# A change to a kernel

A Trainium2 kernel in raw Bass for eight cores. Each change is traced through the code before it is run; then its result is given, and at the end why.

## The inputs

From the reference program:

~~~python
kernel_name = 'mk_macaron_d1_jaxref_1024_c74e7c'
~~~

The reference program's inputs, by name, type and shape, before any split over the cores:

~~~text
L0_attn_x: float32 [8, 4096, 1024]
L0_attn_w: float32 [1024]
L0_attn_u: float32 [1024]
L0_attn_mix_k: float32 [1024]
L0_attn_mix_v: float32 [1024]
L0_attn_mix_r: float32 [1024]
L0_attn_Wk: float32 [1024, 1024]
L0_attn_Wv: float32 [1024, 1024]
L0_attn_Wr: float32 [1024, 1024]
L0_attn_Wo: float32 [1024, 1024]
L0_ffn_w_gate: float32 [4096, 1024]
L0_ffn_w_up: float32 [4096, 1024]
L0_ffn_w_down: float32 [1024, 4096]
~~~

## The kernel

This version passes the check below. Parts that the changes do not touch are left out, as marked.

~~~python
import contextlib
import numpy as np
import concourse.bass as bass
import concourse.mybir as mybir
from concourse.bass_utils import run_bass_kernel_spmd
F32 = mybir.dt.float32
BF16 = mybir.dt.bfloat16
F16 = mybir.dt.float16
F8 = mybir.dt.float8e4
ALU = mybir.AluOpType
ACT = mybir.ActivationFunctionType
AXX = mybir.AxisListType.X
P = 128
NEG = -1.0e30
RMAGIC = 12582912.0
HMAGIC = 1536.0
def _flat(t):
    return int(np.prod(t.shape[1:]))
def ap2(t, off, n, pcnt=P):
    return bass.AP(t, off, [[_flat(t), pcnt], [1, n]])
def ap3(t, off, d1, s1, d2, s2=1, pcnt=P):
    return bass.AP(t, off, [[_flat(t), pcnt], [s1, d1], [s2, d2]])
class Sig:
    def __init__(self, nc, ctx, name, table):
        self.sem = ctx.enter_context(nc.semaphore(name))
# ... lines 26 to 28 left out
    def tick(self, key=None, by=1):
        self.n += by
        if key is not None:
            self.at[key] = self.n
        return self.sem
    def val(self, key):
        return self.at[key] if self.whole else self.at.get(key, 1)
def build_pass(table, T, C, II):
    NCT = C // P
    TT = 512
    NSUB = TT // P
    NT = T // TT
    IW = 512
    NIW = II // IW
    NIC = II // P
    NST = NIW * NSUB
    ND = 8
    NJ = NIC // ND
    NW = 11
    NFIRST = 3
    UB = 4096
    XW = TT + 16
    KD = 4
    NSLOT = NCT + 2
    SLOT_FIRST = {0: 0, 1: 2, 2: 5, 3: 8, 4: 11, 5: 14, 6: 17, 7: 20, 8: 23, 9: 26}
    SLOT_LATER = {4: 0, 5: 5, 6: 10, 7: 15, 8: 20, 9: 24}
    nc = bass.Bass("TRN2", target_bir_lowering=False, dynamic_dma_scratch_size=1024)
    x_in = nc.dram_tensor("x", [T, C], F32, kind="ExternalInput").ap()
    out = nc.dram_tensor("out", [T, C], F32, kind="ExternalOutput").ap()
    wf_in = nc.dram_tensor("Wffn", [24, P, UB], F32, kind="ExternalInput").ap()
    wa_in = nc.dram_tensor("Watt", [16, P, UB // 2], F32, kind="ExternalInput").ap()
    prm_d = nc.dram_tensor("prm", [P, 5 * NCT], F32, kind="ExternalInput").ap()
    scr_f = nc.dram_tensor("scr_f", [24, P, UB], F8, kind="Internal").ap()
    scr_a = nc.dram_tensor("scr_a", [16, P, UB // 2], BF16, kind="Internal").ap()
    scr_x1 = nc.dram_tensor("scr_x1", [T, C], F32, kind="Internal").ap()
    scr_x2 = nc.dram_tensor("scr_x2", [T, C], F32, kind="Internal").ap()
    ctx = contextlib.ExitStack()
    with ctx:
        def sbt(name, shape, dt=F32):
            return ctx.enter_context(nc.sbuf_tensor(name, shape, dt))
        def sig(name):
            return Sig(nc, ctx, name, table)
        dv = sig("dve_done")
        ac = sig("act_done")
# ... lines 73 to 75 left out
        ch_in = [sig(f"chunk_landed{i}") for i in range(8)]
        q8_st = [sig(f"ternary_stored{i}") for i in range(2)]
        at_in = [sig(f"attn_chunk_landed{i}") for i in range(2)]
        at_st = [sig(f"attn_chunk_stored{i}") for i in range(2)]
        w_in = [sig(f"unit_landed{i}") for i in range(NW)]
        x_ld = sig("x_landed")
        x_st = sig("x_stored")
        xqT_in = [sig(f"xqT_landed{i}") for i in range(NSUB)]
        hqT_in = [sig(f"hqT_landed{i}") for i in range(NSUB)]
        xnT_in = [sig(f"xnT_landed{i}") for i in range(NSUB)]
        psA = ctx.enter_context(nc.psum_tensor("psA", [P, 8, 512], F32))
        def psum(bank, n, pcnt=P):
            return ap2(psA, bank * 512, n, pcnt)
# ... lines 89 to 93 left out
        ones = sbt("ones", [P, P])
        mhalf = sbt("mhalf", [P, NSUB])
        red = sbt("red", [P, 24])
        acc = sbt("acc", [P, 3])
        wmean = sbt("wmean", [P, 3])
        winv = sbt("winv", [P, 3])
        wk127 = sbt("wk127", [P, 3])
        magic = sbt("magic", [P, 1])
# ... lines 102 to 107 left out
        amax = sbt("amax", [P, NSUB])
        ainv = sbt("ainv", [P, NSUB])
        qs = sbt("qs", [P, NSUB])
        gsc = [sbt(f"gsc{f}", [P, NSUB]) for f in range(2)]
        usc = [sbt(f"usc{f}", [P, NSUB]) for f in range(2)]
        dsc = [sbt(f"dsc{f}", [P, NSUB]) for f in range(2)]
        hm = sbt("hm", [P, NSUB, NIW // 2 + 1])
        ha = sbt("ha", [P, NSUB])
        wkd = sbt("wkd", [P, 1])
        hs = sbt("hs", [P, NSUB])
        xs = sbt("xs", [P, NSUB, C])
        xqT = sbt("xqT", [P, NCT, TT], F16)
        sctx = contextlib.ExitStack()
        def sb0(name, shape, dt=F32):
            return sctx.enter_context(nc.sbuf_tensor(name, shape, dt))
        atf = [sb0(f"atf{i}", [P, UB // 2]) for i in range(2)]
        atb = [sb0(f"atb{i}", [P, UB // 2], BF16) for i in range(2)]
        sctx.close()
        kvr_sb = [sbt(nm, [P, NCT, TT], F16) for nm in ("k_sb", "v_sb", "sr_sb")]
        k_sb, v_sb, sr_sb = kvr_sb
        sctx = contextlib.ExitStack()
        wch = [sb0(f"wch{i}", [P, UB]) for i in range(8)]
        junk = sb0("junk", [P, UB], F16)
        qf = [sb0(f"qf{i}", [P, UB], F16) for i in range(2)]
        q8 = [sb0(f"q8{i}", [P, UB], F8) for i in range(2)]
        sctx.close()
        sctx = contextlib.ExitStack()
        ring = [sb0(f"ring{i}", [P, UB // 2], BF16) for i in range(NW)]
        ring8 = [r.bitcast(F8) for r in ring]
        hbuf = sb0("hbuf", [P, NSUB, II], F16)
        hqT = sb0("hqT", [P, NIC, TT], F16)
        gate = [sb0(f"gate{i}", [P, IW]) for i in range(4)]
        xnT = sb0("xnT", [P, NCT, XW], BF16)
        lrp = [sb0(f"lrp{i}", [P, NCT, TT], BF16) for i in range(2)]
        rwk = lrp[1]
        wctx = contextlib.ExitStack()
        def sb1(name, shape, dt=F32):
            return wctx.enter_context(nc.sbuf_tensor(name, shape, dt))
        ob = sb1("ob", [P, TT + 1])
        pb = sb1("pb", [P, TT + 1])
        qb = sb1("qb", [P, TT + 1])
# ... lines 149 to 153 left out
        wctx = contextlib.ExitStack()
        cen = [sb1(f"cen{i}", [P, C]) for i in range(NSUB)]
        xq = [sb1(f"xq{i}", [P, C], F16) for i in range(NSUB)]
# ... lines 157 to 159 left out
        units = []
# ... lines 161 to 171 left out
            if r >= 1:
                units += [("dn1", r - 1, k) for k in range(ND)]
        unit_no = {u: n for n, u in enumerate(units)}
        def unit_src(ph, k):
            if ph in ("gu0", "gu1"):
                return scr_f[(k % 2) * 8 + k // 2, :, :]
            if ph in ("dn0", "dn1"):
                return scr_f[16 + k, :, :]
            if ph == "kvr":
                return scr_a[k, :, :]
            return scr_a[12 + k, :, :]
        def x_rows(t, i):
            return bass.AP(t.tensor, i * TT * C, [[C, P], [P * C, NSUB], [1, C]])
        def sync_prog(e):
            e.dma_start(prm[:], prm_d[:, :]).then_inc(prm_in.tick("all", 16), 16)
            e.dma_start(xs[:], x_rows(x_in, 0)).then_inc(x_ld.tick(("lnx", 0), 16), 16)
            def chunk(m):
                e.dma_start(wch[m % 8][:], wf_in[m, :, :]).then_inc(ch_in[m % 8].tick(m, 16), 16)
            for m in range(8):
                chunk(m)
            for m in range(24):
                if m + 8 < 24:
                    e.wait_ge(dv.sem, dv.val(("t1", m)))
                    chunk(m + 8)
                e.wait_ge(dv.sem, dv.val(("tern", m)))
                e.dma_start(scr_f[m, :, :], q8[m % 2][:]).then_inc(q8_st[m % 2].tick(m, 16), 16)
            for i in range(2):
                e.wait_ge(q8_st[i].sem, q8_st[i].n)
            def cast_load(a):
                if a >= 2:
                    e.wait_ge(po.sem, po.val(("cast", a - 2)))
                e.dma_start(atf[a % 2][:], wa_in[a, :, :]).then_inc(at_in[a % 2].tick(a, 16), 16)
            def cast_store(a):
                e.wait_ge(po.sem, po.val(("cast", a)))
                e.dma_start(scr_a[a, :, :], atb[a % 2][:]).then_inc(at_st[a % 2].tick(a, 16), 16)
            def turn_xq(f, t):
                for sub in range(NSUB):
                    e.wait_ge(dv.sem, dv.val(("xq", f, t, sub)))
                    e.dma_start_transpose(ap3(xqT, sub * P, NCT, TT, P), xq[sub][:]
                                          ).then_inc(xqT_in[sub].tick((f, t), 16), 16)
            def turn_xn(t):
                for sub in range(NSUB):
                    e.wait_ge(dv.sem, dv.val(("xn", t, sub)))
                    e.dma_start_transpose(ap3(xnT, 16 + sub * P, NCT, XW, P), xn[sub][:]
                                          ).then_inc(xnT_in[sub].tick(t, 16), 16)
            def turn_hq(f, t, sub):
                e.wait_ge(dv.sem, dv.val(("hq", f, t, sub)))
                e.dma_start_transpose(ap3(hqT, sub * P, NIC, TT, P), ap2(hbuf, sub * II, II)
                                      ).then_inc(hqT_in[sub].tick((f, t), 16), 16)
            def after(ph, t, k):
                if ph in ("gu0", "gu1"):
                    f = int(ph == "gu1")
                    if k == 2 * NIW - 3:
                        turn_hq(f, t, 0)
# ... lines 226 to 231 left out
                    turn_xq(1, t - 1)
                if ph == "wo" and t == NT - 1 and k == 3:
                    turn_xq(1, t)
                if ph == "dn0" and t == 0 and k == ND - 1:
                    turn_xn(0)
                if ph == "gu1" and t + 1 < NT and k == 3:
                    turn_xn(t + 1)
                if ph == "kvr" and t + 1 < NT and k == 11:
                    turn_xq(0, t + 1)
                if ph == "gu0" and t == 0:
                    if k == 0:
                        cast_load(0)
                        cast_load(1)
                    cast_store(k)
                    if k + 2 < 16:
                        cast_load(k + 2)
                if ph == "gu0" and k == 1 and t >= 2:
                    e.wait_ge(dv.sem, dv.val(("dev", 1, t - 2, NSUB - 1)))
                    e.dma_start(x_rows(out, t - 2), xs[:]).then_inc(x_st.tick(("out", t - 2), 16), 16)
                if ph == "gu0" and k == 6 and t >= 1:
                    if t >= 2:
                        e.wait_ge(x_st.sem, x_st.val(("out", t - 2)))
                    else:
                        e.wait_ge(dv.sem, dv.val(("xread", 0, t)))
# ... lines 256 to 260 left out
                    e.wait_ge(dv.sem, dv.val(("xread", 1, t - 1)))
# ... lines 262 to 271 left out
                if ph == "dn1" and t < NT - 1 and k == 1:
                    if t + 2 < NT:
                        e.wait_ge(dv.sem, dv.val(("xread", 0, t + 2)))
# ... lines 275 to 277 left out
                    e.wait_ge(x_st.sem, x_st.val(("x2", t)))
                    e.dma_start(xs[:], x_rows(scr_x2, t)).then_inc(x_ld.tick(("d2", t), 16), 16)
                if ph == "dn1" and t == NT - 2 and k == ND - 1:
                    e.wait_ge(dv.sem, dv.val(("dev", 1, t, NSUB - 1)))
                    e.dma_start(x_rows(out, t), xs[:]).then_inc(x_st.tick(("out", t), 16), 16)
                    e.wait_ge(x_st.sem, x_st.val(("out", t)))
                    e.dma_start(xs[:], x_rows(scr_x1, t + 1)).then_inc(x_ld.tick(("wo", t + 1), 16), 16)
            e.wait_ge(dv.sem, dv.val("prep"))
            turn_xq(0, 0)
            for n, (ph, t, k) in enumerate(units):
                if n >= NW:
                    e.wait_ge(pe.sem, pe.val(("unit", n - NW)))
                    after(*units[n - NW])
                if ph in ("kvr", "wo") and t == 0:
                    a = k + (12 if ph == "wo" else 0)
                    e.wait_ge(at_st[a % 2].sem, at_st[a % 2].val(a))
                dst = ring[n % NW] if ph in ("kvr", "wo") else ring8[n % NW]
                e.dma_start(dst[:], unit_src(ph, k)).then_inc(w_in[n % NW].tick(n, 16), 16)
            for n in range(len(units) - NW, len(units)):
                e.wait_ge(pe.sem, pe.val(("unit", n)))
                after(*units[n])
            e.wait_ge(dv.sem, dv.val(("dev", 1, NT - 1, NSUB - 1)))
            e.dma_start(x_rows(out, NT - 1), xs[:]).then_inc(x_st.tick(("out", NT - 1), 16), 16)
            e.wait_ge(x_st.sem, x_st.val(("out", NT - 1)))
        def gpsimd_prog(e):
            def own():
                e.wait_ge(po.sem, po.n)
            e.memset(mhalf[:], -0.5).then_inc(po.tick(), 1)
            def root(key):
                e.wait_ge(dv.sem, dv.val(("var", key)))
                var = ap3(mv, 1, NSUB, 2, 1)
                e.tensor_scalar(ve[:], var, 1.0e-5, None, ALU.add).then_inc(po.tick(), 1)
                own()
                e.tensor_tensor(ry[:], ve[:], mhalf[:], ALU.pow).then_inc(po.tick(), 1)
                own()
                e.tensor_tensor(rt[:], ry[:], ry[:], ALU.mult).then_inc(po.tick(), 1)
                own()
                e.tensor_tensor(rt[:], rt[:], ve[:], ALU.mult).then_inc(po.tick(), 1)
                own()
                e.tensor_scalar(rt[:], rt[:], -0.5, 1.5, ALU.mult, ALU.add).then_inc(po.tick(), 1)
                own()
                e.tensor_tensor(rstd[:], ry[:], rt[:], ALU.mult).then_inc(po.tick(("rstd", key)), 1)
            root(("q", 0, 0))
            for a in range(16):
                e.wait_ge(at_in[a % 2].sem, at_in[a % 2].val(a))
                if a >= 2:
                    e.wait_ge(at_st[a % 2].sem, at_st[a % 2].val(a - 2))
                e.tensor_copy(atb[a % 2][:], atf[a % 2][:]).then_inc(po.tick(("cast", a)), 1)
            for r in range(NT + 1):
                if r >= 1:
                    root(("q", 1, r - 1))
                if r < NT:
# ... lines 330 to 332 left out
        def scalar_prog(e):
            def own():
                e.wait_ge(ac.sem, ac.n)
            e.wait_ge(prm_in.sem, prm_in.val("all"))
            e.activation(wneg[:], ap2(prm, 0, NCT), ACT.Exp).then_inc(ac.tick("wexp"), 1)
            def abs_sum(m):
                e.wait_ge(ch_in[m % 8].sem, ch_in[m % 8].val(m))
                own()
                e.activation(junk[:], wch[m % 8][:], ACT.Abs, accum_out=red[:, m:m + 1]
                             ).then_inc(ac.tick(("abs", m)), 1)
            for nb in range(0, 8, 2):
                abs_sum(nb)
            for m in range(24):
                if m % 8 == 0:
                    e.wait_ge(dv.sem, dv.val(("winv", m // 8)))
                if m % 2:
                    e.wait_ge(dv.sem, dv.val(("abs", m)))
                e.activation(wch[m % 8][:], wch[m % 8][:], ACT.Identity, bias=magic[:],
                             scale=winv[:, m // 8:m // 8 + 1]).then_inc(ac.tick(("scaled", m)), 1)
                if m < 16 and m % 8 in (2, 4, 6):
                    abs_sum(m + 6)
                if m < 16 and m % 8 == 7:
                    abs_sum(m + 7)
            gate_free = [0] * 4
            def wkv_slot(t, i):
                if i < NCT:
                    b = i % 2
                    e.wait_ge(dv.sem, dv.val(("A", t, i)))
                    e.activation(ap2(eb[b], 0, 4 * TT), ap2(eb[b], 0, 4 * TT), ACT.Exp
                                 ).then_inc(ac.tick(("ex", t, i)), 1)
                if 1 <= i <= NCT:
                    b = (i - 1) % 2
                    e.wait_ge(dv.sem, dv.val(("B", t, i - 1)))
                    e.activation(dn[b][:], dn[b][:], ACT.Ln).then_inc(ac.tick(), 1)
                    own()
                    e.activation(dn[b][:], dn[b][:], ACT.Exp, scale=-1.0
                                 ).then_inc(ac.tick(("rec", t, i - 1)), 1)
            def gu(f, t, side=None):
                for n in range(NST):
                    iw, sub = n // NSUB, n % NSUB
                    e.wait_ge(pe.sem, pe.val(("g", f, t, n)))
                    if gate_free[n % 4]:
                        e.wait_ge(dv.sem, gate_free[n % 4])
                    e.activation(gate[n % 4][:], psum(2 * (n % 4), IW), ACT.Silu,
                                 scale=gsc[f][:, sub:sub + 1]).then_inc(ac.tick(("gate", f, t, n)), 1)
                    gate_free[n % 4] = dv.val(("h", f, t, n))
                    if side is not None:
                        side(n)
            for r in range(NT + 1):
                s0 = KD if r >= 2 else 0
                starts = SLOT_LATER if r >= 2 else SLOT_FIRST
                def wkv_side(n):
                    for i in range(s0, NCT + 1):
                        if starts[i + 1] == n:
                            wkv_slot(r - 1, i)
                if r < NT:
                    gu(0, r, wkv_side if r >= 1 else None)
                else:
                    for i in range(s0, NCT + 1):
                        wkv_slot(r - 1, i)
                if r >= 1:
                    gu(1, r - 1)
                if r < NT:
                    for m in range(3):
                        for dch in range(NCT):
                            e.wait_ge(pe.sem, pe.val(("kvr", r, m, dch)))
                            e.activation(ap2(kvr_sb[m], dch * TT, TT), psum((m * NCT + dch) % 8, TT),
                                         ACT.Sigmoid if m == 2 else ACT.Copy
                                         ).then_inc(ac.tick(("kvr", r, m, dch)), 1)
                if 1 <= r < NT:
                    for i in range(KD):
                        wkv_slot(r, i)
        def vector_prog(e):
            def own():
                e.wait_ge(dv.sem, dv.n)
# ... lines 408 to 411 left out
            e.memset(stQ[:], 0.0).then_inc(dv.tick(), 1)
            e.wait_ge(ac.sem, ac.val("wexp"))
            e.tensor_scalar(wneg[:], wneg[:], -1.0, None, ALU.mult).then_inc(dv.tick(), 1)
            def abs_sum(m):
                e.wait_ge(ch_in[m % 8].sem, ch_in[m % 8].val(m))
                e.tensor_reduce(red[:, m:m + 1], wch[m % 8][:], AXX, ALU.add,
                                apply_absolute_value=True).then_inc(dv.tick(("abs", m)), 1)
            for nb in range(1, 8, 2):
                abs_sum(nb)
            for m in range(24):
                oi = m // 8
                if m % 8 == 0:
                    e.wait_ge(ac.sem, ac.val(("abs", m + 6)))
                    own()
                    e.tensor_reduce(acc[:, oi:oi + 1], red[:, m:m + 8], AXX, ALU.add
                                    ).then_inc(dv.tick(("acc", oi)), 1)
                    e.wait_ge(pe.sem, pe.val(("sum", oi)))
                    e.tensor_scalar(wmean[:, oi:oi + 1], psum(oi, 1), 1.0 / (C * II), 1.0e-5,
                                    ALU.mult, ALU.max).then_inc(dv.tick(), 1)
                    own()
                    e.reciprocal(winv[:, oi:oi + 1], wmean[:, oi:oi + 1]
                                 ).then_inc(dv.tick(("winv", oi)), 1)
                    if oi < 2:
                        e.tensor_scalar(wk127[:, oi:oi + 1], wmean[:, oi:oi + 1], 1.0 / 127.0, None,
                                        ALU.mult).then_inc(dv.tick(), 1)
                    else:
                        e.tensor_scalar(wkd[:], wmean[:, 2:3], 0.5, None, ALU.mult).then_inc(dv.tick(), 1)
                b = m % 2
                e.wait_ge(ac.sem, ac.val(("scaled", m)))
                e.tensor_scalar(qf[b][:], wch[m % 8][:], RMAGIC, 1.0, ALU.subtract, ALU.min
                                ).then_inc(dv.tick(("t1", m)), 1)
                own()
                if m >= 2:
                    e.wait_ge(q8_st[b].sem, q8_st[b].val(m - 2))
                e.tensor_scalar(q8[b][:], qf[b][:], -1.0, None, ALU.max, saturate=False
                                ).then_inc(dv.tick(("tern", m)), 1)
                if m < 16 and m % 8 in (3, 5, 7):
                    abs_sum(m + 6)
                if m < 16 and m % 8 == 7:
                    abs_sum(m + 8)
            for i in range(2):
                e.wait_ge(q8_st[i].sem, q8_st[i].n)
            e.memset(hm[:], 0.0).then_inc(dv.tick("prep"), 1)
            own()
            def stats(key):
                for sub in range(NSUB):
                    for j in range(2):
                        e.bn_stats(st6[:, sub, 6 * j:6 * j + 6], ap2(xs, sub * C + 512 * j, 512)
                                   ).then_inc(dv.tick(), 1)
                    yield
                own()
                for sub in range(NSUB):
                    e.bn_aggr(mv[:, sub, :], ap3(st6, sub * 12, 2, 6, 6)
                              ).then_inc(dv.tick(("var", key)), 1)
                yield
            def ln_quant(f, t):
                for _ in stats(("q", f, t)):
                    pass
                own()
                for sub in range(NSUB):
                    e.tensor_scalar(cen[sub][:], ap2(xs, sub * C, C), mv[:, sub, 0:1], None,
                                    ALU.subtract).then_inc(dv.tick(("xread", f, t)), 1)
                own()
                for sub in range(NSUB):
                    e.tensor_reduce(amax[:, sub:sub + 1], cen[sub][:], AXX, ALU.max,
                                    apply_absolute_value=True).then_inc(dv.tick(), 1)
                own()
                e.wait_ge(po.sem, po.val(("rstd", ("q", f, t))))
                e.tensor_tensor(amax[:], amax[:], rstd[:], ALU.mult).then_inc(dv.tick(), 1)
                own()
                e.tensor_scalar(amax[:], amax[:], 1.0e-5, None, ALU.max).then_inc(dv.tick(), 1)
                own()
                e.reciprocal(ainv[:], amax[:]).then_inc(dv.tick(), 1)
                e.tensor_scalar(gsc[f][:], amax[:], wk127[:, 0:1], None, ALU.mult).then_inc(dv.tick(), 1)
                e.tensor_scalar(usc[f][:], amax[:], wk127[:, 1:2], None, ALU.mult).then_inc(dv.tick(), 1)
                own()
                e.scalar_tensor_tensor(qs[:], ainv[:], 127.0, rstd[:], ALU.mult, ALU.mult
                                       ).then_inc(dv.tick(), 1)
                own()
                for sub in range(NSUB):
                    e.tensor_scalar(xq[sub][:], cen[sub][:], qs[:, sub:sub + 1], HMAGIC,
                                    ALU.mult, ALU.add).then_inc(dv.tick(), 1)
                    own()
                    e.tensor_scalar(xq[sub][:], xq[sub][:], HMAGIC, None, ALU.subtract
                                    ).then_inc(dv.tick(("xq", f, t, sub)), 1)
# ... lines 497 to 597 left out
                e.wait_ge(ac.sem, ac.val(("kvr", t, 2, NCT - 1)))
# ... lines 599 to 602 left out
            def wkv_slot(t, i):
                if i == 0:
                    wkv_begin(t)
                if i < NCT:
                    yield from wkv_A(t, i)
                if 1 <= i <= NCT:
                    yield from wkv_B(t, i - 1)
                if i >= 2:
                    yield from wkv_C(t, i - 2)
            def wkv(t, i0, i1):
                for i in range(i0, i1):
                    yield from wkv_slot(t, i)
            def wkv_paced(t, starts, pace):
                step = 0
                for i, at in starts.items():
                    while step < at:
                        yield
                        step += 1
                    k = 0
                    for _ in wkv_slot(t, i):
                        k += 1
                        if k % pace == 0:
                            yield
                            step += 1
# ... lines 627 to 648 left out
                    e.wait_ge(ac.sem, ac.val(("gate", f, t, n)))
# ... lines 650 to 670 left out
            def down_out(f, t):
                for sub in range(NSUB):
                    e.wait_ge(pe.sem, pe.val(("dn", f, t, sub)))
                    e.scalar_tensor_tensor(ap2(xs, sub * C, C), psum(2 * sub, C), dsc[f][:, sub:sub + 1],
                                           ap2(xs, sub * C, C), ALU.mult, ALU.add
                                           ).then_inc(dv.tick(("dev", f, t, sub)), 1)
            e.wait_ge(x_ld.sem, x_ld.val(("lnx", 0)))
            ln_quant(0, 0)
            for r in range(NT + 1):
                s0 = KD if r >= 2 else 0
                if r < NT:
                    gu(0, r, iter(()) if r == 0 else wkv_paced(r - 1, SLOT_FIRST, 3) if r == 1
                       else wkv_paced(r - 1, SLOT_LATER, 2), 1)
                else:
                    for _ in wkv(r - 1, s0, NSLOT):
                        pass
                if r >= 1:
                    e.wait_ge(x_ld.sem, x_ld.val(("wo", r - 1)))
                    for sub in range(NSUB):
                        e.wait_ge(pe.sem, pe.val(("wo", r - 1, sub)))
                        e.tensor_tensor(ap2(xs, sub * C, C), psum(2 * sub, C), ap2(xs, sub * C, C), ALU.add
                                        ).then_inc(dv.tick(("x2", r - 1, sub)), 1)
                    own()
                    ln_quant(1, r - 1)
                if r < NT:
                    if r:
                        e.wait_ge(x_ld.sem, x_ld.val(("d1", r)))
                    down_out(0, r)
                    own()
                if r >= 1:
# ... lines 701 to 705 left out
                    e.wait_ge(pe.sem, pe.val(("kvr", r, 0, NCT - 1)))
# ... lines 707 to 711 left out
                if r >= 1:
                    if r < NT:
                        for _ in wkv(r, 0, KD):
                            pass
                        e.wait_ge(x_ld.sem, x_ld.val(("d2", r - 1)))
                    down_out(1, r - 1)
        def tensor_prog(e):
            e.wait_ge(dv.sem, dv.val("ones"))
            for oi in range(3):
                e.wait_ge(dv.sem, dv.val(("acc", oi)))
                e.matmul(psum(oi, 1), ones[:], acc[:, oi:oi + 1], start=True, stop=True
                         ).then_inc(pe.tick(("sum", oi)), 1)
            dv_out = [0] * 8
            ac_out = [0] * 8
            def bank(b):
                if dv_out[b]:
                    e.wait_ge(dv.sem, dv_out[b])
                if ac_out[b]:
                    e.wait_ge(ac.sem, ac_out[b])
                dv_out[b] = ac_out[b] = 0
                return b
            def landed(u):
                n = unit_no[u]
                e.wait_ge(w_in[n % NW].sem, w_in[n % NW].val(n))
                return n % NW
            def used(u):
                pe.at[("unit", unit_no[u])] = pe.n
            def gu(f, t):
                ph = f"gu{f}"
                for iw in range(NIW):
                    for sub in range(NSUB):
                        n = iw * NSUB + sub
                        b = 2 * (n % 4)
                        if iw == 0:
                            e.wait_ge(xqT_in[sub].sem, xqT_in[sub].val((f, t)))
                        for j, nm_ in ((0, "g"), (1, "u")):
                            s = landed((ph, t, 2 * iw + j)) if sub == 0 else unit_no[(ph, t, 2 * iw + j)] % NW
                            bank(b + j)
                            for ct in range(NCT):
                                mm = e.matmul(psum(b + j, IW), ap2(xqT, ct * TT + sub * P, P),
                                              bass.AP(ring8[s], ct * IW, [[UB, P], [1, IW]]),
                                              start=(ct == 0), stop=(ct == NCT - 1))
                            mm.then_inc(pe.tick((nm_, f, t, n)), 1)
                            if sub == NSUB - 1:
                                used((ph, t, 2 * iw + j))
                        ac_out[b] = ac.val(("gate", f, t, n))
                        dv_out[b + 1] = dv.val(("h", f, t, n))
            def down(f, t):
                ph = f"dn{f}"
                def block(k, sub):
                    s = unit_no[(ph, t, k)] % NW
                    for j in range(NJ):
                        for cw in range(2):
                            mm = e.matmul(psum(2 * sub + cw, 512),
                                          ap2(hqT, (k * NJ + j) * TT + sub * P, P),
                                          bass.AP(ring8[s], j * C + cw * 512, [[UB, P], [1, 512]]),
                                          start=(k == 0 and j == 0), stop=(k == ND - 1 and j == NJ - 1))
                    mm.then_inc(pe.tick(("dn", f, t, sub)), 1)
                    if sub == NSUB - 1:
                        used((ph, t, k))
# ... lines 772 to 842 left out
def kernel(L0_attn_x, L0_attn_w, L0_attn_u, L0_attn_mix_k, L0_attn_mix_v,
# ... lines 844 to 846 left out
    B, T, C = x.shape
    II = int(L0_ffn_w_gate.shape[0])
    def rows_units(w):
        w = np.asarray(w, np.float32).reshape(8, 512, 8, 128)
        return w.transpose(0, 3, 2, 1).reshape(8, 128, 4096)
    def cols_units(w, n):
        w = np.asarray(w, np.float32).reshape(C, n, -1, 128)
        return w.transpose(1, 3, 2, 0).reshape(n, 128, -1)
    def proj_units(w):
        w = np.asarray(w, np.float32).reshape(4, 2, 128, 8, 128)
        return w.transpose(0, 4, 1, 3, 2).reshape(4, 128, 2048)
# ... lines 858 to 875 left out
~~~

## The check

Each version is built for the chip and then run in the instruction-level simulator with its race detector on. The run must end, and the outputs must be finite and agree with the reference within bounds. A version can fail by a data race, a semaphore race, a deadlock, NaN or inf, wrong values, a read of memory that it has not written, or a refusal by the build. The simulator fills memory that was never written with NaN and refuses most reads of bytes that still belong to an earlier tile.

## Change 1, to the kernel above

~~~diff
--- before.py
+++ after.py
@@ -45,11 +45,13 @@
     ND = 8
     NJ = NIC // ND
     NW = 11
+    NW0 = 5
     NFIRST = 3
     UB = 4096
     XW = TT + 16
     KD = 4
     NSLOT = NCT + 2
+    SUM_BANK = (0, 1, 6)
     SLOT_FIRST = {0: 0, 1: 2, 2: 5, 3: 8, 4: 11, 5: 14, 6: 17, 7: 20, 8: 23, 9: 26}
     SLOT_LATER = {4: 0, 5: 5, 6: 10, 7: 15, 8: 20, 9: 24}
     nc = bass.Bass("TRN2", target_bir_lowering=False, dynamic_dma_scratch_size=1024)
@@ -114,6 +116,7 @@
         hm = sbt("hm", [P, NSUB, NIW // 2 + 1])
         ha = sbt("ha", [P, NSUB])
         wkd = sbt("wkd", [P, 1])
+        prepd = sbt("prepd", [P, 1])
         hs = sbt("hs", [P, NSUB])
         xs = sbt("xs", [P, NSUB, C])
         xqT = sbt("xqT", [P, NCT, TT], F16)
@@ -123,26 +126,34 @@
         atf = [sb0(f"atf{i}", [P, UB // 2]) for i in range(2)]
         atb = [sb0(f"atb{i}", [P, UB // 2], BF16) for i in range(2)]
         sctx.close()
+        sctx = contextlib.ExitStack()
+        atw = sb0("atw", [P, UB])
+        junk = sb0("junk", [P, UB], F16)
+        sctx.close()
         kvr_sb = [sbt(nm, [P, NCT, TT], F16) for nm in ("k_sb", "v_sb", "sr_sb")]
         k_sb, v_sb, sr_sb = kvr_sb
         sctx = contextlib.ExitStack()
-        wch = [sb0(f"wch{i}", [P, UB]) for i in range(8)]
-        junk = sb0("junk", [P, UB], F16)
-        qf = [sb0(f"qf{i}", [P, UB], F16) for i in range(2)]
-        q8 = [sb0(f"q8{i}", [P, UB], F8) for i in range(2)]
-        sctx.close()
-        sctx = contextlib.ExitStack()
-        ring = [sb0(f"ring{i}", [P, UB // 2], BF16) for i in range(NW)]
+        ring = [sb0(f"ring{i}", [P, UB // 2], BF16) for i in range(NW0)]
+        gate = [sb0(f"gate{i}", [P, IW]) for i in range(4)]
+        lctx = contextlib.ExitStack()
+        cen0 = [lctx.enter_context(nc.sbuf_tensor(f"cen0{i}", [P, C], F32)) for i in range(NSUB)]
+        xq0 = [lctx.enter_context(nc.sbuf_tensor(f"xq0{i}", [P, C], F16)) for i in range(NSUB)]
+        lctx.close()
+        hbuf = sb0("hbuf", [P, NSUB, II], F16)
+        wctx = contextlib.ExitStack()
+        def sb1(name, shape, dt=F32):
+            return wctx.enter_context(nc.sbuf_tensor(name, shape, dt))
+        wch = [ap2(sb1(f"wch{i}", [P, UB]), 0, UB) for i in range(6)] + [ap2(atw, 0, UB), ap2(xs, 0, UB)]
+        qf = sb1("qf", [P, UB], F16)
+        q8 = [sb1(f"q8{i}", [P, UB], F8) for i in range(2)]
+        wctx.close()
+        ring += [sb0(f"ring{i}", [P, UB // 2], BF16) for i in range(NW0, NW)]
         ring8 = [r.bitcast(F8) for r in ring]
-        hbuf = sb0("hbuf", [P, NSUB, II], F16)
         hqT = sb0("hqT", [P, NIC, TT], F16)
-        gate = [sb0(f"gate{i}", [P, IW]) for i in range(4)]
         xnT = sb0("xnT", [P, NCT, XW], BF16)
         lrp = [sb0(f"lrp{i}", [P, NCT, TT], BF16) for i in range(2)]
         rwk = lrp[1]
         wctx = contextlib.ExitStack()
-        def sb1(name, shape, dt=F32):
-            return wctx.enter_context(nc.sbuf_tensor(name, shape, dt))
         ob = sb1("ob", [P, TT + 1])
         pb = sb1("pb", [P, TT + 1])
         qb = sb1("qb", [P, TT + 1])
@@ -172,6 +183,13 @@
             if r >= 1:
                 units += [("dn1", r - 1, k) for k in range(ND)]
         unit_no = {u: n for n, u in enumerate(units)}
+        N0 = 2 * NIW
+        def slot(n):
+            return n % NW0 if n < N0 else (5, 6, 7, 8, 9, 10, 1, 2, 3, 4, 0)[(n - N0) % NW]
+        def before(n):
+            if n < N0:
+                return n - NW0
+            return N0 - NW0 + n - N0 - (NW - NW0) if n < N0 + NW else n - NW
         def unit_src(ph, k):
             if ph in ("gu0", "gu1"):
                 return scr_f[(k % 2) * 8 + k // 2, :, :]
@@ -186,17 +204,10 @@
             e.dma_start(prm[:], prm_d[:, :]).then_inc(prm_in.tick("all", 16), 16)
             e.dma_start(xs[:], x_rows(x_in, 0)).then_inc(x_ld.tick(("lnx", 0), 16), 16)
             def chunk(m):
-                e.dma_start(wch[m % 8][:], wf_in[m, :, :]).then_inc(ch_in[m % 8].tick(m, 16), 16)
-            for m in range(8):
-                chunk(m)
-            for m in range(24):
-                if m + 8 < 24:
-                    e.wait_ge(dv.sem, dv.val(("t1", m)))
-                    chunk(m + 8)
+                e.dma_start(wch[m % 8], wf_in[m, :, :]).then_inc(ch_in[m % 8].tick(m, 16), 16)
+            def ternary_store(m):
                 e.wait_ge(dv.sem, dv.val(("tern", m)))
                 e.dma_start(scr_f[m, :, :], q8[m % 2][:]).then_inc(q8_st[m % 2].tick(m, 16), 16)
-            for i in range(2):
-                e.wait_ge(q8_st[i].sem, q8_st[i].n)
             def cast_load(a):
                 if a >= 2:
                     e.wait_ge(po.sem, po.val(("cast", a - 2)))
@@ -204,10 +215,10 @@
             def cast_store(a):
                 e.wait_ge(po.sem, po.val(("cast", a)))
                 e.dma_start(scr_a[a, :, :], atb[a % 2][:]).then_inc(at_st[a % 2].tick(a, 16), 16)
-            def turn_xq(f, t):
+            def turn_xq(f, t, src=xq):
                 for sub in range(NSUB):
                     e.wait_ge(dv.sem, dv.val(("xq", f, t, sub)))
-                    e.dma_start_transpose(ap3(xqT, sub * P, NCT, TT, P), xq[sub][:]
+                    e.dma_start_transpose(ap3(xqT, sub * P, NCT, TT, P), src[sub][:]
                                           ).then_inc(xqT_in[sub].tick((f, t), 16), 16)
             def turn_xn(t):
                 for sub in range(NSUB):
@@ -218,6 +229,8 @@
                 e.wait_ge(dv.sem, dv.val(("hq", f, t, sub)))
                 e.dma_start_transpose(ap3(hqT, sub * P, NIC, TT, P), ap2(hbuf, sub * II, II)
                                       ).then_inc(hqT_in[sub].tick((f, t), 16), 16)
+            CAST_AT = ([("gu0", k) for k in range(11, 16)] + [("dn0", k) for k in range(ND)]
+                       + [("kvr", k) for k in range(3)])
             def after(ph, t, k):
                 if ph in ("gu0", "gu1"):
                     f = int(ph == "gu1")
@@ -232,19 +245,19 @@
                     turn_xq(1, t - 1)
                 if ph == "wo" and t == NT - 1 and k == 3:
                     turn_xq(1, t)
+                if ph == "gu0" and t == 0 and k == 15:
+                    e.dma_start(xs[:], x_rows(x_in, 0)).then_inc(x_ld.tick(("d1", 0), 16), 16)
                 if ph == "dn0" and t == 0 and k == ND - 1:
                     turn_xn(0)
                 if ph == "gu1" and t + 1 < NT and k == 3:
                     turn_xn(t + 1)
                 if ph == "kvr" and t + 1 < NT and k == 11:
                     turn_xq(0, t + 1)
-                if ph == "gu0" and t == 0:
-                    if k == 0:
-                        cast_load(0)
-                        cast_load(1)
-                    cast_store(k)
-                    if k + 2 < 16:
-                        cast_load(k + 2)
+                if t == 0 and (ph, k) in CAST_AT:
+                    a = CAST_AT.index((ph, k))
+                    cast_store(a)
+                    if a + 2 < 16:
+                        cast_load(a + 2)
                 if ph == "gu0" and k == 1 and t >= 2:
                     e.wait_ge(dv.sem, dv.val(("dev", 1, t - 2, NSUB - 1)))
                     e.dma_start(x_rows(out, t - 2), xs[:]).then_inc(x_st.tick(("out", t - 2), 16), 16)
@@ -282,17 +295,47 @@
                     e.dma_start(x_rows(out, t), xs[:]).then_inc(x_st.tick(("out", t), 16), 16)
                     e.wait_ge(x_st.sem, x_st.val(("out", t)))
                     e.dma_start(xs[:], x_rows(scr_x1, t + 1)).then_inc(x_ld.tick(("wo", t + 1), 16), 16)
-            e.wait_ge(dv.sem, dv.val("prep"))
-            turn_xq(0, 0)
-            for n, (ph, t, k) in enumerate(units):
-                if n >= NW:
-                    e.wait_ge(pe.sem, pe.val(("unit", n - NW)))
-                    after(*units[n - NW])
+            used_up = [0]
+            def unit_load(n):
+                ph, t, k = units[n]
+                if before(n) >= 0:
+                    e.wait_ge(pe.sem, pe.val(("unit", before(n))))
+                    while used_up[0] <= before(n):
+                        used_up[0] += 1
+                        after(*units[used_up[0] - 1])
+                if t == 0 and ph in ("gu0", "dn0"):
+                    m = (k % 2) * 8 + k // 2 if ph == "gu0" else 16 + k
+                    e.wait_ge(q8_st[m % 2].sem, q8_st[m % 2].val(m))
                 if ph in ("kvr", "wo") and t == 0:
                     a = k + (12 if ph == "wo" else 0)
                     e.wait_ge(at_st[a % 2].sem, at_st[a % 2].val(a))
-                dst = ring[n % NW] if ph in ("kvr", "wo") else ring8[n % NW]
-                e.dma_start(dst[:], unit_src(ph, k)).then_inc(w_in[n % NW].tick(n, 16), 16)
+                dst = ring[slot(n)] if ph in ("kvr", "wo") else ring8[slot(n)]
+                e.dma_start(dst[:], unit_src(ph, k)).then_inc(w_in[slot(n)].tick(n, 16), 16)
+            for m in range(7):
+                chunk(m)
+            e.wait_ge(dv.sem, dv.val(("xread", 0, 0)))
+            chunk(7)
+            for m in range(16):
+                e.wait_ge(dv.sem, dv.val(("t1", m)))
+                chunk(m + 8)
+                ternary_store(m)
+                if m == 0:
+                    turn_xq(0, 0, xq0)
+                if 9 <= m <= 11:
+                    unit_load(2 * (m - 9))
+                    if m < 11:
+                        unit_load(2 * (m - 9) + 1)
+            for n in range(NW0, N0):
+                unit_load(n)
+                if n >= 11:
+                    ternary_store(n + 5)
+            for m in range(21, 24):
+                ternary_store(m)
+            e.wait_ge(dv.sem, dv.val("prep"))
+            cast_load(0)
+            cast_load(1)
+            for n in range(N0, len(units)):
+                unit_load(n)
             for n in range(len(units) - NW, len(units)):
                 e.wait_ge(pe.sem, pe.val(("unit", n)))
                 after(*units[n])
@@ -338,21 +381,34 @@
             def abs_sum(m):
                 e.wait_ge(ch_in[m % 8].sem, ch_in[m % 8].val(m))
                 own()
-                e.activation(junk[:], wch[m % 8][:], ACT.Abs, accum_out=red[:, m:m + 1]
+                e.activation(junk[:], wch[m % 8], ACT.Abs, accum_out=red[:, m:m + 1]
                              ).then_inc(ac.tick(("abs", m)), 1)
+            def scaled(m):
+                if m % 8 == 0:
+                    e.wait_ge(dv.sem, dv.val(("winv", m // 8)))
+                if m % 2 and m < 16:
+                    e.wait_ge(dv.sem, dv.val(("abs", m)))
+                own()
+                e.activation(wch[m % 8], wch[m % 8], ACT.Identity, bias=magic[:],
+                             scale=winv[:, m // 8:m // 8 + 1]).then_inc(ac.tick(("scaled", m)), 1)
             for nb in range(0, 8, 2):
                 abs_sum(nb)
-            for m in range(24):
-                if m % 8 == 0:
-                    e.wait_ge(dv.sem, dv.val(("winv", m // 8)))
-                if m % 2:
-                    e.wait_ge(dv.sem, dv.val(("abs", m)))
-                e.activation(wch[m % 8][:], wch[m % 8][:], ACT.Identity, bias=magic[:],
-                             scale=winv[:, m // 8:m // 8 + 1]).then_inc(ac.tick(("scaled", m)), 1)
-                if m < 16 and m % 8 in (2, 4, 6):
+            for m in range(8):
+                scaled(m)
+                if m in (2, 4, 6):
                     abs_sum(m + 6)
-                if m < 16 and m % 8 == 7:
-                    abs_sum(m + 7)
+            abs_sum(14)
+            for m in range(8, 11):
+                scaled(m)
+            def prep_side(n):
+                if n < 5:
+                    scaled(11 + n)
+                elif n < 19 and (n - 5) % 2 == 0:
+                    abs_sum(16 + (n - 5) // 2)
+                elif n == 18:
+                    abs_sum(23)
+                elif 20 <= n < 28:
+                    scaled(16 + n - 20)
             gate_free = [0] * 4
             def wkv_slot(t, i):
                 if i < NCT:
@@ -386,7 +442,7 @@
                         if starts[i + 1] == n:
                             wkv_slot(r - 1, i)
                 if r < NT:
-                    gu(0, r, wkv_side if r >= 1 else None)
+                    gu(0, r, wkv_side if r >= 1 else prep_side)
                 else:
                     for i in range(s0, NCT + 1):
                         wkv_slot(r - 1, i)
@@ -414,45 +470,50 @@
             e.tensor_scalar(wneg[:], wneg[:], -1.0, None, ALU.mult).then_inc(dv.tick(), 1)
             def abs_sum(m):
                 e.wait_ge(ch_in[m % 8].sem, ch_in[m % 8].val(m))
-                e.tensor_reduce(red[:, m:m + 1], wch[m % 8][:], AXX, ALU.add,
+                e.tensor_reduce(red[:, m:m + 1], wch[m % 8], AXX, ALU.add,
                                 apply_absolute_value=True).then_inc(dv.tick(("abs", m)), 1)
-            for nb in range(1, 8, 2):
-                abs_sum(nb)
-            for m in range(24):
-                oi = m // 8
-                if m % 8 == 0:
-                    e.wait_ge(ac.sem, ac.val(("abs", m + 6)))
-                    own()
-                    e.tensor_reduce(acc[:, oi:oi + 1], red[:, m:m + 8], AXX, ALU.add
-                                    ).then_inc(dv.tick(("acc", oi)), 1)
-                    e.wait_ge(pe.sem, pe.val(("sum", oi)))
-                    e.tensor_scalar(wmean[:, oi:oi + 1], psum(oi, 1), 1.0 / (C * II), 1.0e-5,
-                                    ALU.mult, ALU.max).then_inc(dv.tick(), 1)
-                    own()
-                    e.reciprocal(winv[:, oi:oi + 1], wmean[:, oi:oi + 1]
-                                 ).then_inc(dv.tick(("winv", oi)), 1)
-                    if oi < 2:
-                        e.tensor_scalar(wk127[:, oi:oi + 1], wmean[:, oi:oi + 1], 1.0 / 127.0, None,
-                                        ALU.mult).then_inc(dv.tick(), 1)
-                    else:
-                        e.tensor_scalar(wkd[:], wmean[:, 2:3], 0.5, None, ALU.mult).then_inc(dv.tick(), 1)
+            def weight_mean(oi):
+                e.wait_ge(ac.sem, ac.val(("abs", 8 * oi + (7 if oi == 2 else 6))))
+                own()
+                e.tensor_reduce(acc[:, oi:oi + 1], red[:, 8 * oi:8 * oi + 8], AXX, ALU.add
+                                ).then_inc(dv.tick(("acc", oi)), 1)
+                e.wait_ge(pe.sem, pe.val(("sum", oi)))
+                e.tensor_scalar(wmean[:, oi:oi + 1], psum(SUM_BANK[oi], 1), 1.0 / (C * II), 1.0e-5,
+                                ALU.mult, ALU.max).then_inc(dv.tick(("summed", oi)), 1)
+                own()
+                e.reciprocal(winv[:, oi:oi + 1], wmean[:, oi:oi + 1]).then_inc(dv.tick(("winv", oi)), 1)
+                if oi < 2:
+                    e.tensor_scalar(wk127[:, oi:oi + 1], wmean[:, oi:oi + 1], 1.0 / 127.0, None,
+                                    ALU.mult).then_inc(dv.tick(), 1)
+                else:
+                    e.tensor_scalar(wkd[:], wmean[:, 2:3], 0.5, None, ALU.mult).then_inc(dv.tick(), 1)
+            def ternary(m):
                 b = m % 2
+                own()
                 e.wait_ge(ac.sem, ac.val(("scaled", m)))
-                e.tensor_scalar(qf[b][:], wch[m % 8][:], RMAGIC, 1.0, ALU.subtract, ALU.min
+                e.tensor_scalar(qf[:], wch[m % 8], RMAGIC, 1.0, ALU.subtract, ALU.min
                                 ).then_inc(dv.tick(("t1", m)), 1)
+                yield
                 own()
                 if m >= 2:
                     e.wait_ge(q8_st[b].sem, q8_st[b].val(m - 2))
-                e.tensor_scalar(q8[b][:], qf[b][:], -1.0, None, ALU.max, saturate=False
+                e.tensor_scalar(q8[b][:], qf[:], -1.0, None, ALU.max, saturate=False
                                 ).then_inc(dv.tick(("tern", m)), 1)
-                if m < 16 and m % 8 in (3, 5, 7):
-                    abs_sum(m + 6)
-                if m < 16 and m % 8 == 7:
-                    abs_sum(m + 8)
-            for i in range(2):
-                e.wait_ge(q8_st[i].sem, q8_st[i].n)
-            e.memset(hm[:], 0.0).then_inc(dv.tick("prep"), 1)
-            own()
+                yield
+            def prep_rest():
+                for m in range(10, 16):
+                    yield from ternary(m)
+                for _ in range(6):
+                    yield
+                weight_mean(2)
+                yield
+                for m in range(16, 24):
+                    for _ in ternary(m):
+                        pass
+                    yield
+                for i in range(2):
+                    e.wait_ge(q8_st[i].sem, q8_st[i].val(22 + i))
+                e.memset(prepd[:], 0.0).then_inc(dv.tick("prep"), 1)
             def stats(key):
                 for sub in range(NSUB):
                     for j in range(2):
@@ -464,7 +525,7 @@
                     e.bn_aggr(mv[:, sub, :], ap3(st6, sub * 12, 2, 6, 6)
                               ).then_inc(dv.tick(("var", key)), 1)
                 yield
-            def ln_quant(f, t):
+            def ln_quant(f, t, cen=cen, xq=xq):
                 for _ in stats(("q", f, t)):
                     pass
                 own()
@@ -482,8 +543,9 @@
                 e.tensor_scalar(amax[:], amax[:], 1.0e-5, None, ALU.max).then_inc(dv.tick(), 1)
                 own()
                 e.reciprocal(ainv[:], amax[:]).then_inc(dv.tick(), 1)
-                e.tensor_scalar(gsc[f][:], amax[:], wk127[:, 0:1], None, ALU.mult).then_inc(dv.tick(), 1)
-                e.tensor_scalar(usc[f][:], amax[:], wk127[:, 1:2], None, ALU.mult).then_inc(dv.tick(), 1)
+                if t or f:
+                    e.tensor_scalar(gsc[f][:], amax[:], wk127[:, 0:1], None, ALU.mult).then_inc(dv.tick(), 1)
+                    e.tensor_scalar(usc[f][:], amax[:], wk127[:, 1:2], None, ALU.mult).then_inc(dv.tick(), 1)
                 own()
                 e.scalar_tensor_tensor(qs[:], ainv[:], 127.0, rstd[:], ALU.mult, ALU.mult
                                        ).then_inc(dv.tick(), 1)
@@ -675,11 +737,29 @@
                                            ap2(xs, sub * C, C), ALU.mult, ALU.add
                                            ).then_inc(dv.tick(("dev", f, t, sub)), 1)
             e.wait_ge(x_ld.sem, x_ld.val(("lnx", 0)))
-            ln_quant(0, 0)
+            ln_quant(0, 0, cen0, xq0)
+            for nb in range(1, 8, 2):
+                abs_sum(nb)
+            weight_mean(0)
+            for m in range(8):
+                for _ in ternary(m):
+                    pass
+                if m in (3, 5, 7):
+                    abs_sum(m + 6)
+            abs_sum(15)
+            weight_mean(1)
+            own()
+            e.tensor_scalar(gsc[0][:], amax[:], wk127[:, 0:1], None, ALU.mult).then_inc(dv.tick("gsc0"), 1)
+            e.tensor_scalar(usc[0][:], amax[:], wk127[:, 1:2], None, ALU.mult).then_inc(dv.tick(), 1)
+            for m in range(8, 10):
+                for _ in ternary(m):
+                    pass
+            for sub in range(NSUB):
+                e.wait_ge(xqT_in[sub].sem, xqT_in[sub].val((0, 0)))
             for r in range(NT + 1):
                 s0 = KD if r >= 2 else 0
                 if r < NT:
-                    gu(0, r, iter(()) if r == 0 else wkv_paced(r - 1, SLOT_FIRST, 3) if r == 1
+                    gu(0, r, prep_rest() if r == 0 else wkv_paced(r - 1, SLOT_FIRST, 3) if r == 1
                        else wkv_paced(r - 1, SLOT_LATER, 2), 1)
                 else:
                     for _ in wkv(r - 1, s0, NSLOT):
@@ -693,8 +773,7 @@
                     own()
                     ln_quant(1, r - 1)
                 if r < NT:
-                    if r:
-                        e.wait_ge(x_ld.sem, x_ld.val(("d1", r)))
+                    e.wait_ge(x_ld.sem, x_ld.val(("d1", r)))
                     down_out(0, r)
                     own()
                 if r >= 1:
@@ -717,10 +796,13 @@
                     down_out(1, r - 1)
         def tensor_prog(e):
             e.wait_ge(dv.sem, dv.val("ones"))
-            for oi in range(3):
+            def weight_sum(oi):
                 e.wait_ge(dv.sem, dv.val(("acc", oi)))
-                e.matmul(psum(oi, 1), ones[:], acc[:, oi:oi + 1], start=True, stop=True
+                e.matmul(psum(SUM_BANK[oi], 1), ones[:], acc[:, oi:oi + 1], start=True, stop=True
                          ).then_inc(pe.tick(("sum", oi)), 1)
+            weight_sum(0)
+            weight_sum(1)
+            e.wait_ge(dv.sem, dv.val(("summed", 1)))
             dv_out = [0] * 8
             ac_out = [0] * 8
             def bank(b):
@@ -732,8 +814,8 @@
                 return b
             def landed(u):
                 n = unit_no[u]
-                e.wait_ge(w_in[n % NW].sem, w_in[n % NW].val(n))
-                return n % NW
+                e.wait_ge(w_in[slot(n)].sem, w_in[slot(n)].val(n))
+                return slot(n)
             def used(u):
                 pe.at[("unit", unit_no[u])] = pe.n
             def gu(f, t):
@@ -745,7 +827,7 @@
                         if iw == 0:
                             e.wait_ge(xqT_in[sub].sem, xqT_in[sub].val((f, t)))
                         for j, nm_ in ((0, "g"), (1, "u")):
-                            s = landed((ph, t, 2 * iw + j)) if sub == 0 else unit_no[(ph, t, 2 * iw + j)] % NW
+                            s = landed((ph, t, 2 * iw + j)) if sub == 0 else slot(unit_no[(ph, t, 2 * iw + j)])
                             bank(b + j)
                             for ct in range(NCT):
                                 mm = e.matmul(psum(b + j, IW), ap2(xqT, ct * TT + sub * P, P),
@@ -756,10 +838,14 @@
                                 used((ph, t, 2 * iw + j))
                         ac_out[b] = ac.val(("gate", f, t, n))
                         dv_out[b + 1] = dv.val(("h", f, t, n))
+                        if f == 0 and t == 0 and n == 18:
+                            bank(6)
+                            weight_sum(2)
+                            dv_out[6] = dv.val(("summed", 2))
             def down(f, t):
                 ph = f"dn{f}"
                 def block(k, sub):
-                    s = unit_no[(ph, t, k)] % NW
+                    s = slot(unit_no[(ph, t, k)])
                     for j in range(NJ):
                         for cw in range(2):
                             mm = e.matmul(psum(2 * sub + cw, 512),
~~~

### Trace

1. The diff, in order.
- Constants NW0=5 and SUM_BANK=(0,1,6); a new buffer prepd.
- SBUF: atw and junk share a scope with kvr_sb, after the atf/atb scope closes. ring0-4, gate and a lctx scope (cen0, xq0) come next. hbuf overlays lctx. wch0-5, qf and q8 are followed by ring5-10, hqT, xnT and lrp. wch6=atw, wch7=xs.
- slot() and before() replace n % NW.
- sync: chunks, ternary stores and unit loads interleave; CAST_AT moves the casts; xs is reloaded as ("d1",0).
- scalar: scaled()/prep_side. vector: weight_mean, ternary, prep_rest. tensor: weight_sum(2) into bank 6 after n=18.

2. Slot map. N0=2*8=16 if II=4096 (wch has UB=4096, NIW=8, NST=32, NIC=32, NJ=4). Units 0..15 use slots n%5, so 11..15 use 1,2,3,4,0. Unit 16+i for i=0..5 uses slots 5..10, and i=6..10 uses 1,2,3,4,0. before(16)=16-5+0-6=5, before(21)=10, before(22)=11 (slot 1), before(26)=15 (slot 0). before(27)=16, slot 5. The map agrees with its predecessors. w_in[slot] semaphores tick in order per slot. Each reload follows the PE use of the earlier unit, which itself waited for that landing, so at most one DMA per semaphore is in flight.

3. used_up. unit_load(5) waits for unit 0 and runs after(units[0]). By unit 15, after runs for 0..10. At n=16, before=5, so no after runs; at 22, after(11). The final loop runs after for units len-11..len-1; the last load ran up to len-12. None is lost. CAST_AT starts at gu0 k=11, after cast_load(0) and cast_load(1). It has 5+8+3=16 entries.

4. Does cast data arrive before its wait? kvr k loads at t=0 need at_st a=k. Units: gu0 0..15, dn0 16..23, kvr 24..35 (12 units). unit_load(24), kvr 0, has before=13; after runs up to 13, which is CAST_AT index 2, so a=0 is stored. unit 35, kvr 11, has before=24; after(24) is index 13. So a=11 is stored. The following r=1 units are gu0, then wo needing a=12..15. Stores 14 and 15 come from kvr 1 and 2, run at units 36 and 37. These precede wo.
The semaphore at_st[a%2]: store a+2 is issued only after cast(a+2), which waits for at_st of a. The increments are ordered.

5. cast buffers: atf and atb occupy 2*8192+2*4096=24576 B, reused by atw (16384) and junk (8192), 24576 B, then by kvr_sb (3*8*512*2=24576). Does atw/junk finish before cast_load(0)? That load waits for "prep", ticked by Vector after tern 22 and 23 and their stores. ternary(22) waits for scaled(22), which follows abs 22 and 23 on the Activation queue. junk is last written by abs_sum(23), before scaled(16..23) in prep_side. The wait on ("scaled",23) covers it. Order closes.
kvr_sb is written by scalar at ("kvr",0,...) while casts up to a=15 run off atf/atb. cast_load(15) is issued in after(kvr, 0): CAST_AT index 13 is kvr k=0, whose store is 13 and load is 15. Here atf/atb share bytes with k_sb if the scopes really overlay.

6. That overlap is the question: does kvr_sb overlay atf/atb? After sctx.close() the next allocations begin at the freed address: atw+junk, closed, then kvr_sb. All three stand at the same base. k_sb covers bytes 0-8191 (atf0), v_sb 8192-16383 (atf1), sr_sb 16384-24575 (atb0, atb1). In the kernel before the change, all 16 casts went with gu0 at t=0: cast_store(k) for k=0..15 after gu0 unit k, thus all stores were issued by the time after(gu0,15) ran. kvr units came later.

7. Run the new order against kvr at t=0. The tensor queue computes kvr m=0 from units kvr 0..3 (12 units, three projections, four each), and m=0's outputs go to k_sb through `e.activation(ap2(kvr_sb[m], dch * TT, TT), psum(...))`, which waits on pe ("kvr",0,0,dch). proj_units has four units of [128,2,...] per projection, consistent with dch pairs per unit. So ACT writes k_sb[dch 0,1] after unit kvr 0 is consumed. cast_load(15) is issued in after(kvr,0), that is after PE finishes kvr 0, and writes atf1 = v_sb. cast 14 reads atf0 = k_sb: cast_load(14) is issued in after(dn0, 7), index 12.

8. Can k_sb be written while atf0 holds chunk 14? after(dn0,7) is unit 23. It runs at unit_load(n) with before(n)=23, n=34 (kvr 10). Unit 34's load waits for unit 23. By then kvr 0 (unit 24) was loaded at n=24, after unit 13. So kvr 0..9 are loaded already, and PE may compute kvr m=0 and m=1 with no dependence on the casts. ACT then writes k_sb dch 0 with a wait on PE only, as printed: `e.wait_ge(pe.sem, pe.val(("kvr", r, m, dch)))` sits in the left-out area's form above but that activation loop is printed whole. Meanwhile the sync engine at n=34 issues cast_load(14) into atf0 = k_sb bytes.

9. Does anything delay kvr on PE until the casts end? kvr needs xnT, made by Vector from x1 after down_out(0,0), and turn_xn(0) issued by sync in after(dn0, 7), the same call as cast 12. In after, turn_xn(0) is printed before the CAST_AT block. The lines of tensor kvr are left out, but kvr's operand must come from the lerp of xnT, so PE kvr starts after turn_xn. Sync then issues cast_store(12), cast_load(14), then unit 34; then after(24) requires PE to finish kvr unit 0: cast_store(13), cast_load(15); after(25): cast_store(14); after(26): cast_store(15).

10. So cast_load(15) is issued after PE finishes kvr unit 0, and the store of cast 15, from atb1 in the sr_sb bytes, follows unit kvr 2. ACT writes k_sb[dch 0] as soon as PE ticks ("kvr",0,0,0). Gpsimd cast 14 reads atf0, whose bytes are k_sb, when at_in 14 arrives and at_st 12 is done. ACT has no wait on po or at_st in its printed loop. Nothing orders cast_load(14)'s DMA write or cast 14's read against ACT's k_sb write. Likewise cast_load(15) writes atf1 = v_sb while ACT may reach m=1.

11. Could these buffers be disjoint instead? The diff closes atf's scope before atw/junk and before kvr_sb, and closes the second scope too, so a stack allocator places kvr_sb on them.12. The same stack discipline is what makes wch, hbuf and hqT overlay one another, so the layout reads as intended reuse. Growth elsewhere is small: wch 6*16384+8192+8192 B follow hbuf, less than the old 8-chunk block.

13. Remaining places.
- wch5 and below over ring5-10, hqT, xnT: unit_load(16) follows `e.wait_ge(dv.sem, dv.val("prep"))`, closed.
- xs as wch7: chunk(7) waits xread(0,0), ln_quant's last reader of xs; the ("d1",0) reload comes in after(gu0,15), past prep, closed by that order.
- cen0/xq0 (16384+8192 B) under hbuf (32768 B): Vector waits all four xqT_in before gu, so hbuf writes follow the transposes.
- qf single: the own() at the head of ternary guards its reuse.
- Bank 6 at n=18: bank(6) waits for the gate 15 reader, and n=19's matmul waits ("summed",2) through dv_out[6].
- Deadlock: step 18 of prep_rest waits abs 23, issued after gate 18, which depends on h 14 only. ternary_store(16) stands after unit_load(11), and tern 16 needs about n=20, units 10 and 11, both loaded. This progresses.
- hm loses its memset. hm's readers are in quant_h, left out, so an unwritten column there cannot be judged.

14. Weighing. The finding is steps 5 to 10: casts 14 and 15 moved past the start of kvr at t=0, while k_sb, v_sb and sr_sb share the bytes of atf and atb, and the scalar writes carry only a PE wait. cast_load(15) even waits for PE to finish kvr unit 0, so the old order, all casts before kvr, is gone. The Trainium skill says engines run independently except for semaphores, and that concurrent access without one is a hazard. The race between ACT's k_sb/v_sb/sr_sb writes and the cast DMA or Pool copy is present on the printed lines. Wrong values could follow, but the race detector should meet the unordered accesses first. A hidden wait in the kvr tensor code or an unwritten hm column remain the lesser possibilities. The forecast is a data race.

Verdict before the run: it fails with a data race (chance of passing: 21 in 100).

### Result

The version deadlocked.

~~~text
DeadlockException: Deadlock detected!
simulate(): machine quiescent with 5 timeline(s) still parked — deadlock:
  Core 0: PE waits for SP, SP waits for DVE, DVE waits for PE.
  Core 0: PE is stuck at I-11282 (EventSemaphore, just before kernel.py:833): unit_landed0 (Sem119) is 16 and must be >= 32. SP I-141 (DMACopy, kernel.py:313) would add 16, but comes 10 instructions after I-131, where SP is stuck; 47 more instructions would add to it.
  Core 0: SP is stuck at I-131 (EventSemaphore, just before kernel.py:207): dve_done (Sem100) is 96 and must be >= 98. DVE I-4676 (TensorScalarPtr, kernel.py:712) would add 1, but comes 2 instructions after I-4674, where DVE is stuck; 3618 more instructions would add to it.
  Core 0: DVE is stuck at I-4674 (EventSemaphore, just before kernel.py:712): pe_done (Sem102) is 19 and must be >= 20. PE I-11291 (Matmult, kernel.py:833) would add 1, but comes 9 instructions after I-11282, where PE is stuck; 1839 more instructions would add to it.
  Core 0: PL is stuck at I-1733 (EventSemaphore, just before kernel.py:368): attn_chunk_landed0 (Sem115) is 0 and must be >= 16. SP I-189 (DMACopy, kernel.py:214) would add 16, but comes 58 instructions after I-131, where SP is stuck; 7 more instructions would add to it.
  Core 0: ACT is stuck at I-2154 (EventSemaphore, just before kernel.py:432): pe_done (Sem102) is 19 and must be >= 21. PE I-11291 (Matmult, kernel.py:833) would add 1, but comes 9 instructions after I-11282, where PE is stuck; 1839 more instructions would add to it.
~~~

## Trying a fix

`unit_landed0` needs 32: PE is at n=8 and wants unit 5, slot 0's second load. SP loads it only after the m=15 pass. SP waits for ("t1", 14): the load comes ten instructions later, after chunk 22, store 14, chunk 23 and store 15. DVE has 96 of 98; likely `prep_rest` issues that step after h 8, which needs unit 5. The new loop order closes the cycle; unit 5 must precede m=14. Step 13 cleared unit 11 only.

Steps 5 to 10's overlap remains: casts 14 and 15 reuse `kvr_sb`'s bytes without order. Three casts go ahead of unit 16, so none awaits kvr, and ACT waits for the last stores. The dropped `hm` zeroing, likely needed by left-out lines, returns before the first `gu`.

~~~diff
--- before.py
+++ after.py
@@ -230,6 +230,5 @@
                 e.dma_start_transpose(ap3(hqT, sub * P, NIC, TT, P), ap2(hbuf, sub * II, II)
                                       ).then_inc(hqT_in[sub].tick((f, t), 16), 16)
-            CAST_AT = ([("gu0", k) for k in range(11, 16)] + [("dn0", k) for k in range(ND)]
-                       + [("kvr", k) for k in range(3)])
+            CAST_AT = [None] * 3 + [("gu0", k) for k in range(11, 16)] + [("dn0", k) for k in range(ND)]
             def after(ph, t, k):
                 if ph in ("gu0", "gu1"):
@@ -326,5 +325,7 @@
                     if m < 11:
                         unit_load(2 * (m - 9) + 1)
-            for n in range(NW0, N0):
+                if m == 13:
+                    unit_load(NW0)
+            for n in range(NW0 + 1, N0):
                 unit_load(n)
                 if n >= 11:
@@ -335,4 +336,7 @@
             cast_load(0)
             cast_load(1)
+            for a in range(3):
+                cast_store(a)
+                cast_load(a + 2)
             for n in range(N0, len(units)):
                 unit_load(n)
@@ -450,4 +454,7 @@
                     gu(1, r - 1)
                 if r < NT:
+                    if r == 0:
+                        for i in range(2):
+                            e.wait_ge(at_st[i].sem, at_st[i].val(14 + i))
                     for m in range(3):
                         for dch in range(NCT):
@@ -738,4 +745,5 @@
                                            ).then_inc(dv.tick(("dev", f, t, sub)), 1)
             e.wait_ge(x_ld.sem, x_ld.val(("lnx", 0)))
+            e.memset(hm[:], 0.0).then_inc(dv.tick(), 1)
             ln_quant(0, 0, cen0, xq0)
             for nb in range(1, 8, 2):
~~~

Ternary 13 follows h 7, so unit 5 arrives for n=8; ternary 15 then follows h 11, and unit 6 is needed only at n=12. Later loads and stores 16 to 20 each precede the block that needs them. The last cast store follows unit 23, before any kvr unit must finish, so the new ACT wait adds no cycle. The left-out lines may hide another unordered overlap in the reused SBUF, which is the main risk. Chance of passing: 71 in 100.

The patched version passed the check.

The pass confirms that the deadlock is gone; the patched version was not run on a chip. Moving unit 5 cures the cycle, and the casts gain a real order. Unit 16's load now stands behind the first three cast stores. The sentence that step 13 cleared unit 11 only is too narrow: it named units 10 and 11. Fewer yields in `ternary` would not do alone: `weight_mean(2)` would then come too early, waiting on Vector for abs 23, which follows gate 18. Enough of the yields taken out for ternaries 10 to 15 would have to be put back before it. Restoring the `hm` memset rests on a guess at left-out lines. No run tested it or the cast hunks alone.

## Why change 1 failed

A cycle of semaphore waits across in-order queues cannot progress; the rule comes from the code and the message. A chip would hang too, since its engines meet only through semaphores. Before the change, all 24 ternary chunks and their stores ended before `prep`, and no unit load or `gu` came earlier. Likewise all casts were tied to `gu0`, ahead of the `kvr_sb` writes in the same bytes.

The trace in hindsight. Step 13 went wrong: "ternary_store(16) stands after unit_load(11) ... This progresses". It tested only the late part: step 18's wait for abs 23 and the late stores. It assumed units 5 onward were already loading, and never asked what precedes `for n in range(NW0, N0)`. The printed loop to m=15 and the two yields in `ternary` put `tern(15)` at the twelfth advance, in n=11. Vector's `gu` is partly left out, but the argument `1` and the message agree with one advance per n. The same step also puts `tern 16` with units 10 and 11; Vector reaches it after block 19, and it waits for `scaled(16)`, which follows gate 20 and so needs unit 10, but not unit 11.

Three slips did not decide the verdict. Step 1 puts `atw` and `junk` in one scope with `kvr_sb`; their scope closes first, and only the bytes are shared, as step 11 has it. Step 8 lets PE compute kvr before `turn_xn(0)` is issued, which step 9 puts right. Step 12 has `wch` overlay `hbuf`, but in the changed layout it follows `hbuf`.

The race of steps 5 to 10 was never shown by a run, as the deadlock came first. On the printed lines it stands: the shared bytes are there, and ACT's writes wait for PE only. A wait in the left-out kvr lines could still order them. The patched version lacks it: the last cast store is issued after unit 23, and ACT waits for `at_st` 14 and 15 before writing `kvr_sb`. Ranking it first, without running the pacing, was the mistake.

To carry over. When preparation is interleaved with a consumer by a paced generator, tabulate for each load the step that first needs it and the step that issues the last increment the loading queue must pass before it; the second must not wait for the first, directly or through another queue.
